# Cross-attention block followed by a quantized gated feed-forward, with layer norms

A Trainium2 kernel in raw Bass, and a series of changes to it. Each change is traced through the code, then its result is given.

The kernel works on 32 tiles of 128 rows; in slot `s` tile `s+3` is loaded and the stages of tiles `s+2` down to `s-2` run side by side. Each engine has its own instruction stream: a few unrolled slots, a `Fori` loop over four slots at a time, and unrolled slots at the end. The sync engine loads, stacks and stores, the pool engine normalizes and scales, the scalar engine does exponentials, tanh and PSUM evacuation, the vector engine does statistics and maxima, and the tensor engine does matmuls and transposes. Tiles are loaded with heads interleaved over the partitions, so that partition `4j+h` holds row `j` of head `h`, and buffers rotate through rings of four or two. All ordering between engines comes from counting semaphores whose thresholds are a fixed number of increments per tile; `passed` is raised after some looped waits and nothing waits on it.

## The reference

~~~python
import numpy as np
import jax
import jax.numpy as jnp
def _softmax(x, axis=-1):
    return jax.nn.softmax(x, axis=axis)
def _gelu(x):
    return jax.nn.gelu(x, approximate=True)
def _silu(x):
    return jax.nn.silu(x)
def _sigmoid(x):
    return jax.nn.sigmoid(x)
def _layernorm(x, axis=-1, eps=1e-05):
    m = jnp.mean(x, axis=axis, keepdims=True)
    v = jnp.var(x, axis=axis, keepdims=True)
    return (x - m) / jnp.sqrt(v + eps)
def _scatter_add(tgt, idx, src, axis=0):
    return tgt.at[idx].add(src)
def _segment_sum(src, seg, n):
    return jax.ops.segment_sum(src, seg, n)
kernel_name = 'mk_xattn_ffn_d1_seqx_r4_92d52c'
def setup_inputs(seed: int=0):
    np.random.seed(seed)
    _w = jnp.asarray
    def _rec_inputs():
        import jax
        import jax.numpy as jnp
        _rk = jax.random.key(seed)
        x = 7.22e-05 + 1 * jax.random.normal(jax.random.fold_in(_rk, 1), (16, 256, 512), jnp.float32)
        _lenS = 256 - jax.random.randint(jax.random.fold_in(_rk, 7), (16,), 0, max(1, 256 // 4) + 1, jnp.int32)
        _lenS2 = 256 - jax.random.randint(jax.random.fold_in(_rk, 8), (16,), 0, max(1, 256 // 4) + 1, jnp.int32)
        _ctx_2048P = jax.random.normal(jax.random.fold_in(_rk, 11), (16, 16, 512), jnp.float32)
        _ctx_2048c = jax.random.dirichlet(jax.random.fold_in(_rk, 511), 0.3 * jnp.ones((16,), jnp.float32), (16, 256))
        _ctx_2048t = jnp.einsum('bsk,bkd->bsd', _ctx_2048c, _ctx_2048P)
        _ctx_2048t = _ctx_2048t * jax.lax.rsqrt(jnp.mean(jnp.square(_ctx_2048t)) + 1e-12) * 0.953939
        ctx_2048 = 4.13588e-05 + 0.999923 * (_ctx_2048t + 0.3 * jax.random.normal(jax.random.fold_in(_rk, 611), (16, 256, 512), jnp.float32))
        return (x, ctx_2048)
    x, ctx_2048 = _rec_inputs()
    def _L0_xattn_setup():
        import jax, jax.numpy as jnp
        import numpy as np
        N_HEAD = 8
        key = jax.random.key(seed)
        k1, k2, k3 = jax.random.split(key, 3)
        b, d, m = (4, 256, 512)
        c, n = (256, 512)
        q = jax.random.normal(k1, (b, d, m), dtype=jnp.float32)
        k = jax.random.normal(k2, (d // d * b, d, n), dtype=jnp.float32).reshape(b, d, n)
        v = jax.random.normal(k3, (b, c, n), dtype=jnp.float32)
        return {'q': q, 'k': k, 'v': v}
    _L0_xattn_all = _L0_xattn_setup()
    _L0_xattn_in = {k: v for k, v in _L0_xattn_all.items() if k in ()}
    del _L0_xattn_all
    def _L0_ffn_setup():
        import jax, jax.numpy as jnp
        import numpy as np
        D_MODEL = 512
        D_FF = 2048
        def _act_quant(x):
            scale = 127.0 / jnp.clip(jnp.max(jnp.abs(x), axis=-1, keepdims=True), 1e-05)
            xq = jnp.clip(jnp.round(x * scale), -128.0, 127.0) / scale
            return x + jax.lax.stop_gradient(xq - x)
        def _weight_quant(w):
            scale = 1.0 / jnp.clip(jnp.mean(jnp.abs(w)), 1e-05)
            wq = jnp.clip(jnp.round(w * scale), -1.0, 1.0) / scale
            return w + jax.lax.stop_gradient(wq - w)
        def _bitlinear(x, w):
            return jnp.einsum('bsd,fd->bsf', _act_quant(x), _weight_quant(w))
        key = jax.random.key(seed)
        k_x, k_w1, k_w2 = jax.random.split(key, 3)
        x = jax.random.normal(k_x, (4, 1024, D_MODEL), dtype=jnp.float32)
        W1 = jax.random.normal(k_w1, (D_FF, D_MODEL), dtype=jnp.float32) / np.sqrt(D_MODEL)
        W2 = jax.random.normal(k_w2, (D_MODEL, D_FF), dtype=jnp.float32) / np.sqrt(D_FF)
        return {'x': x, 'W1': W1, 'W2': W2}
    _L0_ffn_all = _L0_ffn_setup()
    _L0_ffn_in = {k: v for k, v in _L0_ffn_all.items() if k in ('W1', 'W2')}
    del _L0_ffn_all
    return {'x': x, 'ctx_2048': ctx_2048, 'L0_ffn_W1': _L0_ffn_in['W1'], 'L0_ffn_W2': _L0_ffn_in['W2']}
def reference(x, ctx_2048, L0_ffn_W1, L0_ffn_W2):
    import jax
    import jax.numpy as jnp
    def _L0_xattn_ref(q, k, v):
        import jax, jax.numpy as jnp
        import numpy as np
        N_HEAD = 8
        b, d, m = q.shape
        c = v.shape[1]
        h = N_HEAD
        qh = q.reshape(b * h, d // h, m)
        kh = k.reshape(b * h, d // h, -1)
        vh = v.reshape(b * h, c // h, -1)
        scale = 1.0 / jnp.sqrt(jnp.asarray(d // h, dtype=q.dtype))
        qk = jnp.einsum('bdm,bdn->bmn', qh, kh) * scale
        sm = jax.nn.softmax(qk, axis=-1)
        ret = jnp.einsum('bmn,bcn->bcm', sm, vh)
        return ret.reshape(b, c, m)
    def _L0_ffn_ref(x, W1, W2):
        import jax, jax.numpy as jnp
        import numpy as np
        D_MODEL = 512
        D_FF = 2048
        def _act_quant(x):
            scale = 127.0 / jnp.clip(jnp.max(jnp.abs(x), axis=-1, keepdims=True), 1e-05)
            xq = jnp.clip(jnp.round(x * scale), -128.0, 127.0) / scale
            return x + jax.lax.stop_gradient(xq - x)
        def _weight_quant(w):
            scale = 1.0 / jnp.clip(jnp.mean(jnp.abs(w)), 1e-05)
            wq = jnp.clip(jnp.round(w * scale), -1.0, 1.0) / scale
            return w + jax.lax.stop_gradient(wq - w)
        def _bitlinear(x, w):
            return jnp.einsum('bsd,fd->bsf', _act_quant(x), _weight_quant(w))
        h = jax.nn.silu(_bitlinear(x, W1))
        return _bitlinear(h, W2)
    x = x + _L0_xattn_ref(_layernorm(x, axis=-1), ctx_2048, ctx_2048)
    x = x + _L0_ffn_ref(_layernorm(x, axis=-1), L0_ffn_W1, L0_ffn_W2)
    return x
_drawn_inputs = setup_inputs
def setup_inputs(seed=0):
    import zlib
    import numpy as np
    out = dict(_drawn_inputs(seed))
    spreads = {}
    factors = {}
    for name, (base, spread) in spreads.items():
        noise = np.random.default_rng([zlib.crc32(name.encode()), seed]).standard_normal(out[name].shape)
        drawn = base * np.exp(spread * noise) if base else spread * noise
        out[name] = jnp.asarray(drawn.astype(out[name].dtype))
    for name, factor in factors.items():
        out[name] = (out[name] * factor).astype(out[name].dtype)
    return out
~~~

## The kernel

This version passes the check below.

~~~python
import concourse.bass as bass
from concourse import mybir
from contextlib import ExitStack
B, S, D = 16, 256, 512
HEADS = 8
DH = S // HEADS
F = 2048
P = 128
TILES = B * S // P
TH = P // DH
NC = D // P
UNITS = NC * TH
FC = F // D
FG = F // P
RING = 4
STACK = 16 * 3
EPS = 1e-5
MAGIC = 12582912.0
LEVELS = 127.0
SCALE = DH ** -0.5
REDUCE_MAX = bass.bass_isa.ReduceOp.max
REDUCE_ADD = bass.bass_isa.ReduceOp.add
class Slot:
    def __init__(self, i, b, looped):
        self.i, self.b, self.looped = i, b, looped
    def has(self, off):
        return self.looped or 0 <= RING * self.i + self.b + off < TILES
    def at(self, per_tile, off, more):
        return self.i * (RING * per_tile) + (per_tile * (self.b + off) + more)
    def lap(self, off, each):
        return self.i * each + each * ((self.b + off) // RING + 1)
    def ring(self, off):
        return (self.b + off) % RING
def wait(engine, sem, slot, per_tile, off, more):
    value = slot.at(per_tile, off, more)
    if slot.looped or value > 0:
        engine.wait_ge(sem, value)
def wait_alone(engine, sem, slot, per_tile, off, more, passed):
    wait(engine, sem, slot, per_tile, off, more)
    if slot.looped:
        engine.sem_inc(passed, 1)
def build(nc, x, ctx_in, w1, w2, out):
    f32 = mybir.dt.float32
    f16 = mybir.dt.float16
    ALU = mybir.AluOpType
    ACT = mybir.ActivationFunctionType
    AX = mybir.AxisListType
    x_t = x.rearrange("b (t p) d -> (b t) p d", p=P)
    xi_t = x.rearrange("b (t h j) d -> (b t) j h d", h=TH, j=DH)
    ci_t = ctx_in.rearrange("b (t h j) d -> (b t) j h d", h=TH, j=DH)
    o_t = out.rearrange("b (t p) d -> (b t) p d", p=P)
    w1_v = w1.rearrange("(g p) d -> p g d", p=P)
    w2_v = w2.rearrange("(g p) f -> p g f", p=P)
    stack = ExitStack()
    with stack:
        def sb(name, shape, dt):
            return stack.enter_context(nc.sbuf_tensor(name, shape, dt))
        def pb(name, shape, dt):
            return stack.enter_context(nc.psum_tensor(name, shape, dt))
        def sem(name):
            return stack.enter_context(nc.semaphore(name))
        xs = sb("xs", [P, RING, D], f32)
        xr = sb("xr", [P, 2, D], f32)
        cs = sb("cs", [P, RING, D], f32)
        xn = sb("xn", [P, 2, D], f32)
        qh = sb("qh", [P, 2, D], f16)
        ql = sb("ql", [P, 2, D], f16)
        kh = sb("kh", [P, 2, D], f16)
        kl = sb("kl", [P, 2, D], f16)
        ks = sb("ks", [P, RING, TH, D], f16)
        qs = sb("qs", [P, RING, TH, D], f16)
        vt = sb("vt", [P, 2, NC, P], f32)
        probs = sb("probs", [P, 2, TH, D], f32)
        pvs = sb("pvs", [P, 2, D], f32)
        dns = sb("dns", [P, 2, D], f32)
        rden = sb("rden", [P, D], f32)
        att = sb("att", [P, 2, D], f32)
        x1 = sb("x1", [P, RING, D], f32)
        xn2 = sb("xn2", [P, D], f32)
        xqm = sb("xqm", [P, D], f32)
        xqt = sb("xqt", [P, NC, P], f16)
        th = sb("th", [P, 2, D], f32)
        hu = sb("hu", [P, F], f32)
        hqt = sb("hqt", [P, FG, P], f16)
        ys = sb("ys", [P, 2, D], f32)
        wraw = sb("wraw", [P, F * D // P], f32)
        w1t = sb("w1t", [P, NC, F], f16)
        w2t = sb("w2t", [P, FG, D], f16)
        mx = sb("mx", [P, RING, UNITS], f32)
        cparts = sb("cparts", [P, RING, 2, UNITS], f16)
        crow = sb("crow", [2 * UNITS, 2, P], f16)
        bn1 = sb("bn1", [P, RING, 6], f32)
        mv1 = sb("mv1", [P, RING, 2], f32)
        sm1 = sb("sm1", [P, RING, 8], f32)
        bn2 = sb("bn2", [P, RING, 6], f32)
        mv2 = sb("mv2", [P, RING, 2], f32)
        sm2 = sb("sm2", [P, RING, 8], f32)
        hmx = sb("hmx", [P, RING, FC], f32)
        sm3 = sb("sm3", [P, RING, 8], f32)
        wst = sb("wst", [P, 2, 12], f32)
        half = sb("half", [P, 1], f32)
        ones = sb("ones", [P, DH], f32)
        idf = sb("idf", [P, P], f32)
        idh = sb("idh", [P, P], f16)
        NEGMU, VEPS, RSTD, GABS, GALL, GC, INVG, ESC = range(8)
        AM, AMC, RQ, SQ, HZ = range(3, 8)
        HMAX, HS, HR, QS, FO = range(5)
        st = [pb(f"st{k}", [P, D], f32) for k in range(2)]
        mxp = [pb(f"mxp{k}", [P, D], f32) for k in range(2)]
        pv = pb("pv", [P, D], f32)
        dn = pb("dn", [P, D], f32)
        bank_a = pb("bank_a", [P, D], f32)
        bank_b = pb("bank_b", [P, D], f32)
        x_loaded = [sem(f"x_loaded{r}") for r in range(RING)]
        c_loaded = [sem(f"c_loaded{r}") for r in range(RING)]
        xr_loaded = [sem(f"xr_loaded{r}") for r in range(2)]
        k_stacked = [sem(f"k_stacked{r}") for r in range(RING)]
        q_stacked = [sem(f"q_stacked{r}") for r in range(RING)]
        c_stacked = [sem(f"c_stacked{r}") for r in range(RING)]
        y_stored = [sem(f"y_stored{r}") for r in range(2)]
        consts = sem("consts")
        consts0 = sem("consts0")
        passed = sem("passed")
        ln1 = sem("ln1")
        LN1 = 9
        ln1p = sem("ln1p")
        kh_done = sem("kh_done")
        qh_done = sem("qh_done")
        mx_done = sem("mx_done")
        max_done = sem("max_done")
        cpart_done = sem("cpart_done")
        ct_done = sem("ct_done")
        ct_evac = sem("ct_evac")
        vt_done = sem("vt_done")
        vt_evac = sem("vt_evac")
        st_done = sem("st_done")
        exp_done = sem("exp_done")
        pv_done = sem("pv_done")
        pv_evac = sem("pv_evac")
        ln2 = sem("ln2")
        LN2 = 14
        ln2p = sem("ln2p")
        xqt_done = sem("xqt_done")
        xqt_evac = sem("xqt_evac")
        f1_done = sem("f1_done")
        tanh_done = sem("tanh_done")
        gate_done = sem("gate_done")
        hmax = sem("hmax")
        HM = 9
        hq_done = sem("hq_done")
        ht_done = sem("ht_done")
        ht_evac = sem("ht_evac")
        f2_done = sem("f2_done")
        y_done = sem("y_done")
        w_loaded = [sem(f"w_loaded{k}") for k in range(2)]
        w_abs = sem("w_abs")
        w_step = sem("w_step")
        WS = 7
        w_sum = sem("w_sum")
        w_t = sem("w_t")
        w_evac = sem("w_evac")
        block = stack.enter_context(nc.Block())
        @block.sync
        def _(sp):
            def load(slot, off):
                r = slot.ring(off)
                wait_alone(sp, vt_evac, slot, 1, off - RING, 1, passed)
                t = slot.at(1, off, 0)
                sp.dma_start(xs[:, r, :], xi_t[t, :, :, :]).then_inc(x_loaded[r], 16)
                sp.dma_start(cs[:, r, :], ci_t[t, :, :, :]).then_inc(c_loaded[r], 16)
            def run(slot, loads=True):
                if slot.has(2):
                    r, k = slot.ring(2), slot.ring(2) % 2
                    wait_alone(sp, st_done, slot, UNITS, 2 - RING, UNITS, passed)
                    wait(sp, ln1, slot, LN1, 2, 9)
                    for g, part in enumerate((kh, kl, kh)):
                        sp.dma_start(ks[DH * g:DH * (g + 1), r, :, :], part[:, k, :]).then_inc(k_stacked[r], 16)
                    wait(sp, ln1p, slot, 4, 2, 4)
                    for g, part in enumerate((qh, qh, ql)):
                        sp.dma_start(qs[DH * g:DH * (g + 1), r, :, :], part[:, k, :]).then_inc(q_stacked[r], 16)
                if slot.has(3) and loads:
                    load(slot, 3)
                if slot.has(0):
                    k = slot.ring(0) % 2
                    wait_alone(sp, ln2p, slot, 4, -2, 1, passed)
                    sp.dma_start(xr[:, k, :], x_t[slot.at(1, 0, 0), :, :]).then_inc(xr_loaded[k], 16)
                if slot.has(1):
                    r, k = slot.ring(1), slot.ring(1) % 2
                    wait(sp, ct_evac, slot, 1, 1, 1)
                    sp.dma_start(qs[3 * DH:3 * DH + 2, r, :, :].rearrange("o h m -> o (h m)"), crow[:, k, :]).then_inc(c_stacked[r], 16)
                if slot.has(-2):
                    wait_alone(sp, y_done, slot, 1, -2, 1, passed)
                    sp.dma_start(o_t[slot.at(1, -2, 0), :, :], ys[:, slot.ring(-2) % 2, :]).then_inc(y_stored[slot.ring(-2) % 2], 16)
            for r in range(2):
                sp.sem_inc(y_stored[r], 16)
            first = Slot(0, -3, False)
            load(first, 3)
            load(first, 4)
            sp.dma_start(wraw[:, :].rearrange("p (g d) -> p g d", d=D), w1_v).then_inc(w_loaded[0], 16)
            run(Slot(0, -2, False), loads=False)
            run(Slot(0, -1, False))
            sp.wait_ge(w_t, 16)
            sp.dma_start(wraw[:, :].rearrange("p (g f) -> p g f", f=F), w2_v).then_inc(w_loaded[1], 16)
            run(Slot(0, 0, False))
            run(Slot(0, 1, False))
            LOOPS = 6
            with sp.Fori(0, LOOPS) as i:
                for b in range(2, 2 + RING):
                    run(Slot(i, b, True))
            for s in range(2 + LOOPS * RING, TILES + 2):
                run(Slot(LOOPS, s - LOOPS * RING, False))
            for r in range(2):
                sp.wait_ge(y_stored[r], 16 * (TILES // 2 + 1))
        @block.gpsimd
        def _(pool):
            pool.memset(idf[:, :], 0.0).then_inc(consts0, 1)
            pool.memset(idh[:, :], 0.0).then_inc(consts0, 1)
            pool.memset(ones[:, :], 1.0).then_inc(consts, 1)
            pool.memset(half[:, :], -0.5).then_inc(consts, 1)
            pool.wait_ge(consts0, 2)
            for m in (idf, idh):
                pool.affine_select(out=m[:, :], in_=m[:, :], compare_op=ALU.not_equal, fill=1.0,
                                   base=0, pattern=[[-1, P]], channel_multiplier=1).then_inc(consts, 1)
            pool.wait_ge(consts, 4)
            pool.memset(ks[3 * DH:P, :, :, :], -1.0).then_inc(consts, 1)
            pool.wait_ge(consts, 5)
            def run(slot):
                if slot.has(2):
                    r, k = slot.ring(2), slot.ring(2) % 2
                    sm = sm1[:, r, :]
                    wait_alone(pool, ln1, slot, LN1, 2, 2, passed)
                    pool.partition_all_reduce(sm[:, GALL:GALL + 1], sm[:, GABS:GABS + 1], P, REDUCE_MAX).then_inc(ln1p, 1)
                    wait(pool, ln1, slot, LN1, 2, 5)
                    pool.tensor_tensor(sm[:, RSTD:RSTD + 1], sm[:, VEPS:VEPS + 1], half[:, :], ALU.pow).then_inc(ln1p, 1)
                    wait(pool, ln1p, slot, 4, 2, 2)
                    wait_alone(pool, qh_done, slot, 1, 0, 1, passed)
                    pool.tensor_scalar(xn[:, k, :], xs[:, r, :], sm[:, NEGMU:NEGMU + 1], sm[:, RSTD:RSTD + 1],
                                       ALU.add, ALU.mult).then_inc(ln1p, 1)
                if slot.has(-2):
                    r = slot.ring(-2)
                    wait_alone(pool, hmax, slot, HM, -2, 8, passed)
                    for g in range(FC):
                        pool.tensor_scalar(hu[:, g * D:(g + 1) * D], hu[:, g * D:(g + 1) * D], sm3[:, r, QS:QS + 1], MAGIC,
                                           ALU.mult, ALU.add).then_inc(hq_done, 1)
                if slot.has(2):
                    r, k = slot.ring(2), slot.ring(2) % 2
                    wait(pool, qh_done, slot, 1, 2, 1)
                    if slot.looped or slot.has(0):
                        pool.wait_ge(q_stacked[slot.ring(0)], slot.lap(0, STACK))
                    pool.tensor_tensor(ql[:, k, :], xn[:, k, :], qh[:, k, :], ALU.subtract).then_inc(ln1p, 1)
                if slot.has(-1):
                    r = slot.ring(-1)
                    sm = sm2[:, r, :]
                    wait(pool, ln2, slot, LN2, -1, 5)
                    pool.wait_ge(xr_loaded[r % 2], slot.i * 32 + 16 * ((slot.b - 1) // 2 + 1))
                    pool.tensor_tensor(x1[:, r, :], att[:, r % 2, :], xr[:, r % 2, :], ALU.add).then_inc(ln2p, 1)
                    wait(pool, ln2, slot, LN2, -1, 9)
                    pool.tensor_tensor(sm[:, RSTD:RSTD + 1], sm[:, VEPS:VEPS + 1], half[:, :], ALU.pow).then_inc(ln2p, 1)
                    wait_alone(pool, ln2p, slot, 4, -1, 2, passed)
                    pool.tensor_scalar(xn2[:, :], x1[:, r, :], sm[:, NEGMU:NEGMU + 1], sm[:, RSTD:RSTD + 1],
                                       ALU.add, ALU.mult).then_inc(ln2p, 1)
                    wait(pool, ln2, slot, LN2, -1, 13)
                    wait_alone(pool, xqt_done, slot, 1, -2, 1, passed)
                    pool.tensor_scalar(xqm[:, :], xn2[:, :], sm[:, SQ:SQ + 1], MAGIC, ALU.mult, ALU.add).then_inc(ln2p, 1)
            run(Slot(0, -2, False))
            run(Slot(0, -1, False))
            for k in range(2):
                pool.wait_ge(w_step, WS * k + 1)
                pool.partition_all_reduce(wst[:, k, 5:6], wst[:, k, 4:5], P, REDUCE_ADD).then_inc(w_sum, 1)
            run(Slot(0, 0, False))
            run(Slot(0, 1, False))
            with pool.Fori(0, 7) as i:
                for b in range(2, 2 + RING):
                    run(Slot(i, b, True))
            for s in range(30, TILES + 2):
                run(Slot(7, s - 28, False))
        @block.scalar
        def _(act):
            def exp(slot, u):
                c, h = divmod(u, TH)
                r = slot.ring(0)
                if u == 0:
                    wait(act, ln1, slot, LN1, 0, 8)
                if h == 0:
                    wait(act, pv_done, slot, NC, 0, c - 1)
                wait(act, st_done, slot, UNITS, 0, u + 1)
                act.activation(probs[:, c % 2, h, :], st[u % 2][:, :], ACT.Exp, scale=sm1[:, r, ESC:ESC + 1]).then_inc(exp_done, 1)
            def run(slot):
                for u in range(UNITS):
                    if slot.has(0):
                        exp(slot, u)
                    if slot.has(-1) and u == 2:
                        k = slot.ring(-1) % 2
                        wait(act, pv_done, slot, NC, -1, NC)
                        act.copy(pvs[:, k, :], pv[:, :]).then_inc(pv_evac, 1)
                        act.copy(dns[:, k, :], dn[:, :]).then_inc(pv_evac, 1)
                    if slot.has(2) and u == 3:
                        r, k = slot.ring(2), slot.ring(2) % 2
                        if slot.has(0):
                            act.wait_ge(k_stacked[slot.ring(0)], slot.lap(0, STACK))
                        wait(act, ln1, slot, LN1, 2, 7)
                        act.activation(kh[:, k, :], cs[:, r, :], ACT.Copy, scale=sm1[:, r, INVG:INVG + 1]).then_inc(kh_done, 1)
                    if slot.has(2) and u == 4:
                        k = slot.ring(2) % 2
                        if slot.has(0):
                            act.wait_ge(q_stacked[slot.ring(0)], slot.lap(0, STACK))
                        wait(act, ln1p, slot, 4, 2, 3)
                        act.copy(qh[:, k, :], xn[:, k, :]).then_inc(qh_done, 1)
                    if slot.has(-2) and 3 <= u < 3 + FC:
                        g = u - 3
                        wait(act, ht_done, slot, FC, -2, g + 1)
                        act.activation(hqt[:, NC * g:NC * (g + 1), :], bank_a[:, :].rearrange("p (c t) -> p c t", t=P),
                                       ACT.Copy, bias=-MAGIC).then_inc(ht_evac, 1)
                    if slot.has(1) and u == 7:
                        k = slot.ring(1) % 2
                        wait(act, vt_done, slot, 1, 1, 1)
                        wait(act, pv_done, slot, NC, -1, NC)
                        act.copy(vt[:, k, :, :], bank_a[:, :].rearrange("p (c t) -> p c t", t=P)).then_inc(vt_evac, 1)
                    if slot.has(1) and u == 9:
                        k = slot.ring(1) % 2
                        wait(act, ct_done, slot, 1, 1, 1)
                        if slot.has(-1):
                            act.wait_ge(c_stacked[slot.ring(-1)], slot.lap(-1, 16))
                        act.copy(crow[:, k, :], bank_a[0:2 * UNITS, 0:P // 2].bitcast(f16)).then_inc(ct_evac, 1)
                    if slot.has(-1) and u == 10:
                        wait(act, xqt_done, slot, 1, -1, 1)
                        act.activation(xqt[:, :, :], bank_a[:, :].rearrange("p (c t) -> p c t", t=P),
                                       ACT.Copy, bias=-MAGIC).then_inc(xqt_evac, 1)
                    if slot.has(-1) and 11 <= u < 11 + FC:
                        fc = u - 11
                        bank = (bank_b, bank_a)[fc % 2]
                        wait(act, f1_done, slot, FC, -1, fc + 1)
                        wait(act, gate_done, slot, FC, -1, fc - 1)
                        if fc == 0:
                            wait(act, ln2, slot, LN2, -1, 14)
                        act.activation(th[:, fc % 2, :], bank[:, :], ACT.Tanh,
                                       scale=sm2[:, slot.ring(-1), HZ:HZ + 1]).then_inc(tanh_done, 1)
            run(Slot(0, -2, False))
            run(Slot(0, -1, False))
            for k in range(2):
                act.wait_ge(w_loaded[k], 16)
                for q in range(4):
                    if q + 4 * k:
                        act.wait_ge(w_abs, q + 4 * k)
                    act.activation(hu[:, :], wraw[:, q * F:(q + 1) * F], ACT.Abs,
                                   accum_out=wst[:, k, q:q + 1]).then_inc(w_abs, 1)
                for g in range(16):
                    bank = (bank_a, bank_b)[g % 2]
                    act.wait_ge(w_t, 16 * k + g + 1)
                    dst = w1t[:, :, g * P:(g + 1) * P] if k == 0 else w2t[:, g, :].rearrange("p (c t) -> p c t", t=P)
                    act.activation(dst, bank[:, :].rearrange("p (c t) -> p c t", t=P), ACT.Copy, bias=-MAGIC).then_inc(w_evac, 1)
            run(Slot(0, 0, False))
            run(Slot(0, 1, False))
            with act.Fori(0, 7) as i:
                for b in range(2, 2 + RING):
                    run(Slot(i, b, True))
            for s in range(30, TILES + 2):
                run(Slot(7, s - 28, False))
        @block.vector
        def _(dve):
            def prepare(slot):
                r = slot.ring(2)
                sm = sm1[:, r, :]
                dve.wait_ge(x_loaded[r], slot.lap(2, 16))
                dve.bn_stats(bn1[:, r, :], xs[:, r, :]).then_inc(ln1, 1)
                dve.wait_ge(c_loaded[r], slot.lap(2, 16))
                dve.tensor_reduce(out=sm[:, GABS:GABS + 1], in_=cs[:, r, :], axis=AX.X, op=ALU.max,
                                  apply_absolute_value=True).then_inc(ln1, 1)
                wait_alone(dve, ln1, slot, LN1, 2, 1, passed)
                dve.bn_aggr(mv1[:, r, :], bn1[:, r, :]).then_inc(ln1, 1)
                wait(dve, ln1, slot, LN1, 2, 3)
                dve.tensor_scalar(sm[:, NEGMU:NEGMU + 1], mv1[:, r, 0:1], -1.0, None, ALU.mult).then_inc(ln1, 1)
                dve.tensor_scalar(sm[:, VEPS:VEPS + 1], mv1[:, r, 1:2], EPS, None, ALU.add).then_inc(ln1, 1)
            def key_scale(slot):
                r = slot.ring(2)
                sm = sm1[:, r, :]
                wait(dve, ln1p, slot, 4, 2, 1)
                dve.tensor_scalar(sm[:, GC:GC + 1], sm[:, GALL:GALL + 1], 1e-30, None, ALU.max).then_inc(ln1, 1)
                wait(dve, ln1, slot, LN1, 2, 6)
                dve.reciprocal(sm[:, INVG:INVG + 1], sm[:, GC:GC + 1]).then_inc(ln1, 1)
                dve.tensor_scalar(sm[:, ESC:ESC + 1], sm[:, GC:GC + 1], SCALE, None, ALU.mult).then_inc(ln1, 1)
            def key_low(slot):
                r, k = slot.ring(2), slot.ring(2) % 2
                wait(dve, kh_done, slot, 1, 2, 1)
                dve.scalar_tensor_tensor(out=kl[:, k, :], in0=cs[:, r, :], scalar=sm1[:, r, INVG:INVG + 1],
                                         in1=kh[:, k, :], op0=ALU.mult, op1=ALU.subtract).then_inc(ln1, 1)
            def maximum(slot, u):
                off, m = (1, u + 8) if u < 8 else (2, u - 8)
                if not slot.has(off):
                    return
                wait(dve, mx_done, slot, UNITS, off, m + 1)
                c, h = divmod(m, TH)
                dve.reduce_max(mx[:, slot.ring(off), NC * h + c:NC * h + c + 1], mxp[u % 2][:, :], axis=AX.X).then_inc(max_done, 1)
            def maximum_parts(slot):
                r = slot.ring(1)
                wait(dve, max_done, slot, UNITS, 1, UNITS)
                dve.tensor_copy(cparts[:, r, 0, :], mx[:, r, :]).then_inc(cpart_done, 1)
                wait(dve, cpart_done, slot, 2, 1, 1)
                dve.tensor_tensor(cparts[:, r, 1, :], mx[:, r, :], cparts[:, r, 0, :], ALU.subtract).then_inc(cpart_done, 1)
            def invert(slot, q):
                k = slot.ring(-1) % 2
                w = slice(q * P, (q + 1) * P)
                wait(dve, pv_evac, slot, 2, -1, 2)
                dve.reciprocal(rden[:, w], dns[:, k, w]).then_inc(ln2, 1)
            def attend(slot):
                k = slot.ring(-1) % 2
                wait(dve, ln2, slot, LN2, -1, 4)
                dve.tensor_tensor(att[:, k, :], pvs[:, k, :], rden[:, :], ALU.mult).then_inc(ln2, 1)
            def norm2(slot):
                r = slot.ring(-1)
                sm = sm2[:, r, :]
                wait(dve, ln2p, slot, 4, -1, 1)
                dve.bn_stats(bn2[:, r, :], x1[:, r, :]).then_inc(ln2, 1)
                wait_alone(dve, ln2, slot, LN2, -1, 6, passed)
                dve.bn_aggr(mv2[:, r, :], bn2[:, r, :]).then_inc(ln2, 1)
                wait(dve, ln2, slot, LN2, -1, 7)
                dve.tensor_scalar(sm[:, NEGMU:NEGMU + 1], mv2[:, r, 0:1], -1.0, None, ALU.mult).then_inc(ln2, 1)
                dve.tensor_scalar(sm[:, VEPS:VEPS + 1], mv2[:, r, 1:2], EPS, None, ALU.add).then_inc(ln2, 1)
            def scale2(slot):
                r = slot.ring(-1)
                sm = sm2[:, r, :]
                wait(dve, ln2p, slot, 4, -1, 3)
                dve.tensor_reduce(out=sm[:, AM:AM + 1], in_=xn2[:, :], axis=AX.X, op=ALU.max,
                                  apply_absolute_value=True).then_inc(ln2, 1)
                wait(dve, ln2, slot, LN2, -1, 10)
                dve.tensor_scalar(sm[:, AMC:AMC + 1], sm[:, AM:AM + 1], 1e-5, None, ALU.max).then_inc(ln2, 1)
                wait(dve, ln2, slot, LN2, -1, 11)
                dve.reciprocal(sm[:, RQ:RQ + 1], sm[:, AMC:AMC + 1]).then_inc(ln2, 1)
                wait(dve, ln2, slot, LN2, -1, 12)
                dve.tensor_scalar(sm[:, SQ:SQ + 1], sm[:, RQ:RQ + 1], LEVELS, None, ALU.mult).then_inc(ln2, 1)
                dve.tensor_scalar(sm[:, HZ:HZ + 1], sm[:, AMC:AMC + 1], wst[:, 0, 8:9], None, ALU.mult).then_inc(ln2, 1)
            def gate(slot, fc):
                r = slot.ring(-1)
                bank = (bank_b, bank_a)[fc % 2]
                w = slice(fc * D, (fc + 1) * D)
                wait(dve, tanh_done, slot, FC, -1, fc + 1)
                wait(dve, ht_done, slot, FC, -2, fc + 1)
                dve.scalar_tensor_tensor(out=hu[:, w], in0=th[:, fc % 2, :], scalar=1.0, in1=bank[:, :],
                                         op0=ALU.add, op1=ALU.mult).then_inc(gate_done, 1)
            def hidden_max(slot, fc):
                wait(dve, gate_done, slot, FC, -1, fc + 1)
                dve.tensor_reduce(out=hmx[:, slot.ring(-1), fc:fc + 1], in_=hu[:, fc * D:(fc + 1) * D], axis=AX.X, op=ALU.max,
                                  apply_absolute_value=True).then_inc(hmax, 1)
            def hidden_scale(slot, off):
                r = slot.ring(off)
                sm = sm3[:, r, :]
                hz = sm2[:, r, HZ:HZ + 1]
                wait(dve, hmax, slot, HM, off, 4)
                dve.tensor_reduce(out=sm[:, HMAX:HMAX + 1], in_=hmx[:, r, :], axis=AX.X, op=ALU.max).then_inc(hmax, 1)
                wait(dve, hmax, slot, HM, off, 5)
                dve.tensor_scalar(sm[:, HS:HS + 1], sm[:, HMAX:HMAX + 1], hz, 1e-5, ALU.mult, ALU.max).then_inc(hmax, 1)
                wait(dve, hmax, slot, HM, off, 6)
                dve.reciprocal(sm[:, HR:HR + 1], sm[:, HS:HS + 1]).then_inc(hmax, 1)
                wait(dve, hmax, slot, HM, off, 7)
                dve.tensor_scalar(sm[:, QS:QS + 1], sm[:, HR:HR + 1], LEVELS, hz, ALU.mult, ALU.mult).then_inc(hmax, 1)
                dve.tensor_scalar(sm[:, FO:FO + 1], sm[:, HS:HS + 1], wst[:, 1, 8:9], None, ALU.mult).then_inc(hmax, 1)
            def finish(slot):
                r, k = slot.ring(-2), slot.ring(-2) % 2
                wait(dve, f2_done, slot, FC, -2, FC)
                wait(dve, hmax, slot, HM, -2, 9)
                dve.wait_ge(y_stored[k], slot.i * 32 + 16 * ((slot.b - 2) // 2 + 1))
                dve.scalar_tensor_tensor(out=ys[:, k, :], in0=bank_b[:, :], scalar=sm3[:, r, FO:FO + 1],
                                         in1=x1[:, r, :], op0=ALU.mult, op1=ALU.add).then_inc(y_done, 1)
            def run(slot):
                for u in range(UNITS):
                    maximum(slot, u)
                    if u == 0 and slot.has(-2):
                        hidden_scale(slot, -2)
                    if u == 0 and slot.has(2):
                        prepare(slot)
                    if u == 1 and slot.has(2):
                        key_scale(slot)
                    if u in (3, 4) and slot.has(-1):
                        invert(slot, 2 * (u - 3))
                        invert(slot, 2 * (u - 3) + 1)
                    if u == 4 and slot.has(2):
                        key_low(slot)
                    if u == 5 and slot.has(-1):
                        attend(slot)
                    if u == 7 and slot.has(-1):
                        norm2(slot)
                    if u == 8 and slot.has(1):
                        maximum_parts(slot)
                    if u == 8 and slot.has(-2):
                        finish(slot)
                    if u == 9 and slot.has(-1):
                        scale2(slot)
                    if 12 <= u < 12 + FC and slot.has(-1):
                        gate(slot, u - 12)
                        hidden_max(slot, u - 12)
            run(Slot(0, -2, False))
            run(Slot(0, -1, False))
            for k in range(2):
                n = [WS * k]
                def step(ins):
                    n[0] += 1
                    ins.then_inc(w_step, 1)
                dve.wait_ge(w_abs, 4 * (k + 1))
                w = wst[:, k, :]
                step(dve.tensor_reduce(out=w[:, 4:5], in_=w[:, 0:4], axis=AX.X, op=ALU.add))
                dve.wait_ge(w_sum, k + 1)
                step(dve.tensor_scalar(w[:, 6:7], w[:, 5:6], 1.0 / (F * D), 1e-5, ALU.mult, ALU.max))
                dve.wait_ge(w_step, n[0])
                step(dve.reciprocal(w[:, 7:8], w[:, 6:7]))
                step(dve.tensor_scalar(w[:, 8:9], w[:, 6:7], (0.5 if k == 0 else 1.0) / LEVELS, None, ALU.mult))
                dve.wait_ge(w_step, n[0])
                step(dve.tensor_scalar(wraw[:, :], wraw[:, :], w[:, 7:8], 1.0, ALU.mult, ALU.min))
                dve.wait_ge(w_step, n[0])
                step(dve.tensor_scalar(wraw[:, :], wraw[:, :], -1.0, MAGIC, ALU.max, ALU.add))
                dve.memset(w[:, 9:10], 0.0).then_inc(w_step, 1)
            run(Slot(0, 0, False))
            run(Slot(0, 1, False))
            with dve.Fori(0, 7) as i:
                for b in range(2, 2 + RING):
                    run(Slot(i, b, True))
            for s in range(30, TILES + 2):
                run(Slot(7, s - 28, False))
        @block.tensor
        def _(pe):
            pe.wait_ge(consts, 5)
            def scores(slot, u):
                c, h = divmod(u, TH)
                r = slot.ring(0)
                if u == 0:
                    pe.wait_ge(c_stacked[r], slot.lap(0, 16))
                wait(pe, exp_done, slot, UNITS, 0, u - 1)
                pe.matmul(st[u % 2][:, :], ks[0:3 * DH + 2, r, h, c * P:(c + 1) * P], qs[0:3 * DH + 2, r, h, :],
                          start=True, stop=True).then_inc(st_done, 1)
            def maxima(slot, u):
                off, m = (1, u + 8) if u < 8 else (2, u - 8)
                if not slot.has(off):
                    return
                c, h = divmod(m, TH)
                r = slot.ring(off)
                if m == 0:
                    pe.wait_ge(k_stacked[r], slot.lap(off, STACK))
                    pe.wait_ge(q_stacked[r], slot.lap(off, STACK))
                wait(pe, max_done, slot, UNITS, off, m - 1)
                pe.matmul(mxp[u % 2][:, :], qs[0:3 * DH, r, h, c * P:(c + 1) * P], ks[0:3 * DH, r, h, :],
                          start=True, stop=True).then_inc(mx_done, 1)
            def values(slot, off, c):
                k = slot.ring(off) % 2
                wait(pe, exp_done, slot, UNITS, off, TH * (c + 1))
                if c == 0:
                    wait(pe, vt_evac, slot, 1, off, 1)
                    wait(pe, pv_evac, slot, 2, off, 0)
                for h in range(TH):
                    pe.matmul(pv[DH * h:DH * (h + 1), :], vt[:, k, c, h:P:TH], probs[:, c % 2, h, :],
                              start=(c == 0), stop=(c == NC - 1), skip_group_check=True)
                for h in range(TH):
                    last = pe.matmul(dn[DH * h:DH * (h + 1), :], ones[:, :], probs[:, c % 2, h, :],
                                     start=(c == 0), stop=(c == NC - 1), skip_group_check=True)
                last.then_inc(pv_done, 1)
            def hidden_transpose(slot, g):
                wait(pe, hq_done, slot, FC, -2, g + 1)
                if g == 0:
                    wait(pe, gate_done, slot, FC, -2, FC)
                else:
                    wait(pe, ht_evac, slot, FC, -2, g)
                for j in range(NC):
                    last = pe.transpose(bank_a[:, j * P:(j + 1) * P], hu[:, (NC * g + j) * P:(NC * g + j + 1) * P], idf[:, :])
                last.then_inc(ht_done, 1)
            def second(slot, g):
                wait(pe, ht_evac, slot, FC, -2, g + 1)
                for j in range(NC):
                    f = NC * g + j
                    last = pe.matmul(bank_b[:, :], hqt[:, f, :], w2t[:, f, :], start=(f == 0), stop=(f == FG - 1))
                last.then_inc(f2_done, 1)
            def values_transpose(slot):
                r = slot.ring(1)
                pe.wait_ge(c_loaded[r], slot.lap(1, 16))
                if slot.has(-2):
                    wait(pe, ht_evac, slot, FC, -2, FC)
                elif slot.has(0):
                    wait(pe, ct_evac, slot, 1, 0, 1)
                if slot.has(-1) and not slot.has(-2):
                    wait(pe, xqt_evac, slot, 1, -2, 1)
                for j in range(NC):
                    last = pe.transpose(bank_a[:, j * P:(j + 1) * P], cs[:, r, j * P:(j + 1) * P], idf[:, :])
                last.then_inc(vt_done, 1)
            def maxima_transpose(slot):
                wait(pe, cpart_done, slot, 2, 1, 2)
                wait(pe, vt_evac, slot, 1, 1, 1)
                pe.transpose(bank_a[0:2 * UNITS, 0:P // 2].bitcast(f16), cparts[:, slot.ring(1), :, :].rearrange("p a b -> p (a b)"),
                             idh[:, :]).then_inc(ct_done, 1)
            def tokens_transpose(slot):
                wait(pe, ln2p, slot, 4, -1, 4)
                if slot.has(1):
                    wait(pe, ct_evac, slot, 1, 1, 1)
                elif slot.has(-2):
                    wait(pe, ht_evac, slot, FC, -2, FC)
                for j in range(NC):
                    last = pe.transpose(bank_a[:, j * P:(j + 1) * P], xqm[:, j * P:(j + 1) * P], idf[:, :])
                last.then_inc(xqt_done, 1)
            def first(slot, fc):
                bank = (bank_b, bank_a)[fc % 2]
                if fc == 0:
                    wait(pe, xqt_evac, slot, 1, -1, 1)
                    if slot.has(-2):
                        wait(pe, y_done, slot, 1, -2, 1)
                if fc >= 2:
                    wait(pe, gate_done, slot, FC, -1, fc - 1)
                for j in range(NC):
                    last = pe.matmul(bank[:, :], xqt[:, j, :], w1t[:, j, fc * D:(fc + 1) * D], start=(j == 0), stop=(j == NC - 1))
                last.then_inc(f1_done, 1)
            def run(slot):
                for u in range(UNITS):
                    if slot.has(0):
                        scores(slot, u)
                    maxima(slot, u)
                    if u == 1 and slot.has(-1):
                        values(slot, -1, NC - 1)
                    if u in (5, 9, 13) and slot.has(0):
                        values(slot, 0, (u - 5) // 4)
                    if slot.has(-2):
                        if 3 <= u < 3 + FC:
                            hidden_transpose(slot, u - 3)
                        if 4 <= u < 4 + FC:
                            second(slot, u - 4)
                    if u == 7 and slot.has(1):
                        values_transpose(slot)
                    if u == 9 and slot.has(1):
                        maxima_transpose(slot)
                    if slot.has(-1):
                        if u == 10:
                            tokens_transpose(slot)
                        if 11 <= u < 11 + FC:
                            first(slot, u - 11)
            run(Slot(0, -2, False))
            run(Slot(0, -1, False))
            for k in range(2):
                pe.wait_ge(w_step, WS * k + 6)
                for g in range(16):
                    n = 16 * k + g
                    bank = (bank_a, bank_b)[g % 2]
                    if n >= 2:
                        pe.wait_ge(w_evac, n - 1)
                    for j in range(NC):
                        src = wraw[:, g * D + j * P:g * D + (j + 1) * P] if k == 0 else wraw[:, j * F + g * P:j * F + (g + 1) * P]
                        last = pe.transpose(bank[:, j * P:(j + 1) * P], src, idf[:, :])
                    last.then_inc(w_t, 1)
            pe.wait_ge(w_evac, 32)
            run(Slot(0, 0, False))
            run(Slot(0, 1, False))
            with pe.Fori(0, 7) as i:
                for b in range(2, 2 + RING):
                    run(Slot(i, b, True))
            for s in range(30, TILES + 2):
                run(Slot(7, s - 28, False))
def kernel(x, ctx_2048, L0_ffn_W1, L0_ffn_W2):
    import numpy as np
    import concourse.bacc as bacc
    from concourse.bass_utils import run_bass_kernel_spmd
    nc = bacc.Bacc("TRN2", target_bir_lowering=False, num_devices=1)
    arrays, args = {}, []
    for name, a in (("x", x), ("ctx", ctx_2048), ("w1", L0_ffn_W1), ("w2", L0_ffn_W2)):
        arrays[name] = np.ascontiguousarray(a)
        args.append(nc.dram_tensor(name, a.shape, mybir.dt.from_np(arrays[name].dtype), kind="ExternalInput").ap())
    args.append(nc.dram_tensor("out", x.shape, mybir.dt.float32, kind="ExternalOutput").ap())
    build(nc, *args)
    return run_bass_kernel_spmd(nc, [arrays], core_ids=[0]).results[0]["out"]
~~~

## The check

Each version is built for the chip and then run in the instruction-level simulator with its race detector on. The run must end, and the outputs must be finite and agree with the reference within bounds. A version can fail by a data race (a PSUM bank conflict among them), a semaphore race, a deadlock, NaN or inf, wrong values, a read of memory that it has not written, or a refusal by the build. The simulator fills memory that was never written with NaN and refuses most reads of bytes that still belong to an earlier tile.

## Change 1, to the kernel above

~~~diff
--- before.py
+++ after.py
@@ -366,7 +366,7 @@
                 dve.wait_ge(c_loaded[r], slot.lap(2, 16))
                 dve.tensor_reduce(out=sm[:, GABS:GABS + 1], in_=cs[:, r, :], axis=AX.X, op=ALU.max,
                                   apply_absolute_value=True).then_inc(ln1, 1)
-                wait_alone(dve, ln1, slot, LN1, 2, 1, passed)
+                wait_alone(dve, ln1, slot, LN1, 2, 1, consts)
                 dve.bn_aggr(mv1[:, r, :], bn1[:, r, :]).then_inc(ln1, 1)
                 wait(dve, ln1, slot, LN1, 2, 3)
                 dve.tensor_scalar(sm[:, NEGMU:NEGMU + 1], mv1[:, r, 0:1], -1.0, None, ALU.mult).then_inc(ln1, 1)
@@ -411,7 +411,7 @@
                 sm = sm2[:, r, :]
                 wait(dve, ln2p, slot, 4, -1, 1)
                 dve.bn_stats(bn2[:, r, :], x1[:, r, :]).then_inc(ln2, 1)
-                wait_alone(dve, ln2, slot, LN2, -1, 6, passed)
+                wait_alone(dve, ln2, slot, LN2, -1, 6, consts)
                 dve.bn_aggr(mv2[:, r, :], bn2[:, r, :]).then_inc(ln2, 1)
                 wait(dve, ln2, slot, LN2, -1, 7)
                 dve.tensor_scalar(sm[:, NEGMU:NEGMU + 1], mv2[:, r, 0:1], -1.0, None, ALU.mult).then_inc(ln2, 1)
~~~

In the vector engine's `prepare` and `norm2`, the increment that `wait_alone` issues after its wait in looped slots goes to `consts` instead of `passed`. Two things are to be checked: whether every wait on `consts` is met by the setup increments alone and ordered safely against the vector engine's new ones, and whether `bn_aggr` stays held behind its `ln1` or `ln2` wait.

Setup on the pool engine raises `consts` five times: two memsets, two `affine_select` calls, the memset of `ks`. The waits on it are 4 and 5 on the pool engine and 5 at the top of the tensor engine's stream. The vector engine adds two per looped slot, 56 over 28 slots. In `run(Slot(0, -2, False))`, which is not looped, `key_scale` waits for `ln1p` at 1, raised only below `pool.wait_ge(consts, 5)`, and `maximum` waits for `mx_done` at 1, raised only below `pe.wait_ge(consts, 5)`. All three waits have therefore passed on setup increments before the first new one is issued.

Inside `wait_alone` the `wait` line stands ahead of `engine.sem_inc(passed, 1)`, and the last argument only names what is raised. For tile t the thresholds stay 9t+1 on `ln1`, where `bn_stats` is the first of nine, and 14t+6 on `ln2`, where `bn_stats` follows four `invert` and one `attend`. `bn_aggr` comes behind that wait in the vector engine's strict FIFO queue, so `bn1` and `bn2` are written when it reads them.

Verdict: it passes the check.

Result: the version passed the check.

## Change 2, to the kernel above

~~~diff
--- before.py
+++ after.py
@@ -545,7 +545,7 @@
                     wait(pe, vt_evac, slot, 1, off, 1)
                     wait(pe, pv_evac, slot, 2, off, 0)
                 for h in range(TH):
-                    pe.matmul(pv[DH * h:DH * (h + 1), :], vt[:, k, c, h:P:TH], probs[:, c % 2, h, :],
+                    pe.matmul(pv[DH * h:DH * (h + 1), :], vt[:, k, c, DH * h:DH * (h + 1)], probs[:, c % 2, h, :],
                               start=(c == 0), stop=(c == NC - 1), skip_group_check=True)
                 for h in range(TH):
                     last = pe.matmul(dn[DH * h:DH * (h + 1), :], ones[:, :], probs[:, c % 2, h, :],
@@ -647,6 +647,8 @@
                     run(Slot(i, b, True))
             for s in range(30, TILES + 2):
                 run(Slot(7, s - 28, False))
+import concourse.bass_isa as _isa
+REDUCE_MAX, REDUCE_ADD = _isa.ReduceOp.max, _isa.ReduceOp.add
 def kernel(x, ctx_2048, L0_ffn_W1, L0_ffn_W2):
     import numpy as np
     import concourse.bacc as bacc
~~~

In `values`, the stationary slice of `vt` becomes the contiguous columns `DH * h:DH * (h + 1)` instead of `h:P:TH`, and `REDUCE_MAX` and `REDUCE_ADD` are bound again after `build`. Two things are to be checked: whether those columns hold head `h`'s context rows as `ci_t` loads them into `cs`, and whether the rebound names give the same reduce operations when `build` runs.

`ci_t` orders a tile as `j h d`, so partition 4j+h of `cs` holds context row 32h+j. `values_transpose` turns partitions into columns, and `vt[:, k, c, p]` is therefore partition p. The slice `h:P:TH` takes columns h, h+4, and so on, which are the 32 rows of head h in order. The slice `DH * h:DH * (h + 1)` takes partitions 32h to 32h+31: j from 8h to 8h+7, eight rows from each of the four heads. `probs[:, c % 2, h, :]` still belongs to head h alone, because the stacking DMAs split partitions as (j, h). Column p now supplies row 32(p%4)+p//4 to output row p, and the two agree only at p = 0 and p = 127.

`REDUCE_MAX` and `REDUCE_ADD` are module names that `build` looks up when `kernel` calls it, after the rebinding; they still name `ReduceOp.max` and `ReduceOp.add`. That place holds.

No wait or buffer changes, so the program ends, but 126 of every 128 rows of `pv`, and with them `att` and `x1`, are built from the wrong context rows.

Verdict: it gives wrong values.

Result: the version gave wrong values.

~~~text
output 0 (16, 256, 512): relative error 2.439e-01 (under 2e-2 is asked for); farthest at (11, 78, 372): 0.7077463865280151 for -2.3061821460723877
~~~

## Change 3, to the kernel above

~~~diff
--- before.py
+++ after.py
@@ -233,12 +233,12 @@
                     wait(pool, ln1, slot, LN1, 2, 5)
                     pool.tensor_tensor(sm[:, RSTD:RSTD + 1], sm[:, VEPS:VEPS + 1], half[:, :], ALU.pow).then_inc(ln1p, 1)
                     wait(pool, ln1p, slot, 4, 2, 2)
-                    wait_alone(pool, qh_done, slot, 1, 0, 1, passed)
+                    wait_alone(pool, qh_done, slot, 1, 0, 1, consts)
                     pool.tensor_scalar(xn[:, k, :], xs[:, r, :], sm[:, NEGMU:NEGMU + 1], sm[:, RSTD:RSTD + 1],
                                        ALU.add, ALU.mult).then_inc(ln1p, 1)
                 if slot.has(-2):
                     r = slot.ring(-2)
-                    wait_alone(pool, hmax, slot, HM, -2, 8, passed)
+                    wait_alone(pool, hmax, slot, HM, -2, 8, consts)
                     for g in range(FC):
                         pool.tensor_scalar(hu[:, g * D:(g + 1) * D], hu[:, g * D:(g + 1) * D], sm3[:, r, QS:QS + 1], MAGIC,
                                            ALU.mult, ALU.add).then_inc(hq_done, 1)
~~~

The pool engine's `wait_alone` calls on `qh_done` and `hmax` now increment `consts` rather than `passed` in looped slots. Two things are to be checked: whether every wait on `consts`, in the pool and tensor engines, is satisfied by the setup writes alone and ordered safely against the new increments, and whether the writes of `xn` and `hu` remain held by their waits.

The setup raises `consts` five times, all on the pool engine, which also waits for 4 and 5 itself; the tensor engine waits for 5. The new increments, two per looped slot, sit on the pool engine below its own two waits. Before its loop that engine runs `run(Slot(0, 1, False))`, where `wait(pool, ln2, slot, LN2, -1, 5)` needs `ln2` at 5. The fifth increment is `attend`, behind four `invert`, behind `pv_evac` at 2, behind `pv_done` at 4, which `values` raises below `pe.wait_ge(consts, 5)`. That wait has passed before any new increment exists.

`wait_alone` still runs `wait` first, with unchanged thresholds. Tile t writes the half of `xn` that tile t-2 used. `qh_done` at t-1 means the scalar engine's copies of tiles 0 to t-2 are done, and `ln1p` at 4t+2 covers tile t-2's `ql` subtraction, the other reader. For `hu`, `hmax` at 9t+8 comes after the four `hidden_max` reads and the write of `QS`, the eighth increment of nine. Both writes remain held.

Verdict: it passes the check.

Result: the version passed the check.

## Change 4, to the kernel above

~~~diff
--- before.py
+++ after.py
@@ -13,13 +13,11 @@
 FC = F // D
 FG = F // P
 RING = 4
-STACK = 16 * 3
+STACK = 16 * 3 * TH
 EPS = 1e-5
 MAGIC = 12582912.0
 LEVELS = 127.0
 SCALE = DH ** -0.5
-REDUCE_MAX = bass.bass_isa.ReduceOp.max
-REDUCE_ADD = bass.bass_isa.ReduceOp.add
 class Slot:
     def __init__(self, i, b, looped):
         self.i, self.b, self.looped = i, b, looped
@@ -46,8 +44,7 @@
     ACT = mybir.ActivationFunctionType
     AX = mybir.AxisListType
     x_t = x.rearrange("b (t p) d -> (b t) p d", p=P)
-    xi_t = x.rearrange("b (t h j) d -> (b t) j h d", h=TH, j=DH)
-    ci_t = ctx_in.rearrange("b (t h j) d -> (b t) j h d", h=TH, j=DH)
+    c_t = ctx_in.rearrange("b (t p) d -> (b t) p d", p=P)
     o_t = out.rearrange("b (t p) d -> (b t) p d", p=P)
     w1_v = w1.rearrange("(g p) d -> p g d", p=P)
     w2_v = w2.rearrange("(g p) f -> p g f", p=P)
@@ -60,7 +57,6 @@
         def sem(name):
             return stack.enter_context(nc.semaphore(name))
         xs = sb("xs", [P, RING, D], f32)
-        xr = sb("xr", [P, 2, D], f32)
         cs = sb("cs", [P, RING, D], f32)
         xn = sb("xn", [P, 2, D], f32)
         qh = sb("qh", [P, 2, D], f16)
@@ -164,30 +160,30 @@
         def _(sp):
             def load(slot, off):
                 r = slot.ring(off)
-                wait_alone(sp, vt_evac, slot, 1, off - RING, 1, passed)
+                wait_alone(sp, ln2p, slot, 4, off - RING, 1, passed)
                 t = slot.at(1, off, 0)
-                sp.dma_start(xs[:, r, :], xi_t[t, :, :, :]).then_inc(x_loaded[r], 16)
-                sp.dma_start(cs[:, r, :], ci_t[t, :, :, :]).then_inc(c_loaded[r], 16)
+                sp.dma_start(xs[:, r, :], x_t[t, :, :]).then_inc(x_loaded[r], 16)
+                sp.dma_start(cs[:, r, :], c_t[t, :, :]).then_inc(c_loaded[r], 16)
             def run(slot, loads=True):
                 if slot.has(2):
                     r, k = slot.ring(2), slot.ring(2) % 2
                     wait_alone(sp, st_done, slot, UNITS, 2 - RING, UNITS, passed)
                     wait(sp, ln1, slot, LN1, 2, 9)
                     for g, part in enumerate((kh, kl, kh)):
-                        sp.dma_start(ks[DH * g:DH * (g + 1), r, :, :], part[:, k, :]).then_inc(k_stacked[r], 16)
+                        for h in range(TH):
+                            sp.dma_start(ks[DH * g:DH * (g + 1), r, h, :], part[DH * h:DH * (h + 1), k, :]).then_inc(k_stacked[r], 16)
                     wait(sp, ln1p, slot, 4, 2, 4)
                     for g, part in enumerate((qh, qh, ql)):
-                        sp.dma_start(qs[DH * g:DH * (g + 1), r, :, :], part[:, k, :]).then_inc(q_stacked[r], 16)
+                        for h in range(TH):
+                            sp.dma_start(qs[DH * g:DH * (g + 1), r, h, :], part[DH * h:DH * (h + 1), k, :]).then_inc(q_stacked[r], 16)
                 if slot.has(3) and loads:
                     load(slot, 3)
-                if slot.has(0):
-                    k = slot.ring(0) % 2
-                    wait_alone(sp, ln2p, slot, 4, -2, 1, passed)
-                    sp.dma_start(xr[:, k, :], x_t[slot.at(1, 0, 0), :, :]).then_inc(xr_loaded[k], 16)
                 if slot.has(1):
                     r, k = slot.ring(1), slot.ring(1) % 2
                     wait(sp, ct_evac, slot, 1, 1, 1)
-                    sp.dma_start(qs[3 * DH:3 * DH + 2, r, :, :].rearrange("o h m -> o (h m)"), crow[:, k, :]).then_inc(c_stacked[r], 16)
+                    for part in range(2):
+                        sp.dma_start(qs[3 * DH + part:3 * DH + part + 1, r, :, :].rearrange("o h (c m) -> o (h c) m", m=P),
+                                     crow[UNITS * part:UNITS * (part + 1), k, :]).then_inc(c_stacked[r], 16)
                 if slot.has(-2):
                     wait_alone(sp, y_done, slot, 1, -2, 1, passed)
                     sp.dma_start(o_t[slot.at(1, -2, 0), :, :], ys[:, slot.ring(-2) % 2, :]).then_inc(y_stored[slot.ring(-2) % 2], 16)
@@ -252,8 +248,7 @@
                     r = slot.ring(-1)
                     sm = sm2[:, r, :]
                     wait(pool, ln2, slot, LN2, -1, 5)
-                    pool.wait_ge(xr_loaded[r % 2], slot.i * 32 + 16 * ((slot.b - 1) // 2 + 1))
-                    pool.tensor_tensor(x1[:, r, :], att[:, r % 2, :], xr[:, r % 2, :], ALU.add).then_inc(ln2p, 1)
+                    pool.tensor_tensor(x1[:, r, :], att[:, r % 2, :], xs[:, r, :], ALU.add).then_inc(ln2p, 1)
                     wait(pool, ln2, slot, LN2, -1, 9)
                     pool.tensor_tensor(sm[:, RSTD:RSTD + 1], sm[:, VEPS:VEPS + 1], half[:, :], ALU.pow).then_inc(ln2p, 1)
                     wait_alone(pool, ln2p, slot, 4, -1, 2, passed)
@@ -320,7 +315,7 @@
                         k = slot.ring(1) % 2
                         wait(act, ct_done, slot, 1, 1, 1)
                         if slot.has(-1):
-                            act.wait_ge(c_stacked[slot.ring(-1)], slot.lap(-1, 16))
+                            act.wait_ge(c_stacked[slot.ring(-1)], slot.lap(-1, 32))
                         act.copy(crow[:, k, :], bank_a[0:2 * UNITS, 0:P // 2].bitcast(f16)).then_inc(ct_evac, 1)
                     if slot.has(-1) and u == 10:
                         wait(act, xqt_done, slot, 1, -1, 1)
@@ -522,7 +517,7 @@
                 c, h = divmod(u, TH)
                 r = slot.ring(0)
                 if u == 0:
-                    pe.wait_ge(c_stacked[r], slot.lap(0, 16))
+                    pe.wait_ge(c_stacked[r], slot.lap(0, 32))
                 wait(pe, exp_done, slot, UNITS, 0, u - 1)
                 pe.matmul(st[u % 2][:, :], ks[0:3 * DH + 2, r, h, c * P:(c + 1) * P], qs[0:3 * DH + 2, r, h, :],
                           start=True, stop=True).then_inc(st_done, 1)
@@ -545,7 +540,7 @@
                     wait(pe, vt_evac, slot, 1, off, 1)
                     wait(pe, pv_evac, slot, 2, off, 0)
                 for h in range(TH):
-                    pe.matmul(pv[DH * h:DH * (h + 1), :], vt[:, k, c, h:P:TH], probs[:, c % 2, h, :],
+                    pe.matmul(pv[DH * h:DH * (h + 1), :], vt[:, k, c, DH * h:DH * (h + 1)], probs[:, c % 2, h, :],
                               start=(c == 0), stop=(c == NC - 1), skip_group_check=True)
                 for h in range(TH):
                     last = pe.matmul(dn[DH * h:DH * (h + 1), :], ones[:, :], probs[:, c % 2, h, :],
@@ -647,6 +642,8 @@
                     run(Slot(i, b, True))
             for s in range(30, TILES + 2):
                 run(Slot(7, s - 28, False))
+import concourse.bass_isa as _isa
+REDUCE_MAX, REDUCE_ADD = _isa.ReduceOp.max, _isa.ReduceOp.add
 def kernel(x, ctx_2048, L0_ffn_W1, L0_ffn_W2):
     import numpy as np
     import concourse.bacc as bacc
~~~

Tiles load in natural row order, the stacking DMAs are split per head or part, and `xr` is dropped so that `x1` adds `xs`, with `load` waiting on `ln2p`. Two things are to be checked: whether that `ln2p` wait follows every reader of the `xs` and `cs` slots being refilled, and whether `STACK` and the `c_stacked` thresholds equal the increments their DMAs make.

In slot s, `load` refills the ring slot of tile s-1 after `ln2p` reaches 4(s-1)+1, raised by the `x1` addition that reads `xs`. That addition waits for `attend`, which rests on `pv_evac` and `pv_done`. `values` needs `vt_evac`, so the transpose of `cs` is done, and `exp_done`, which leads back through `scores`, `c_stacked`, `ct_evac`, `cpart_done` and `max_done` to `maxima`. `maxima` needs both stacks, whose DMAs wait for `ln1` at 9 and `ln1p` at 4 per tile, after `bn_stats`, the `GABS` reduce, `kh`, `kl` and `xn`. The addition is the last reader of the `xs` slot and comes after every reader of the `cs` slot. The wait also ends: what the sync engine issues after it in slot s, the `crow` DMAs of tile s+1 and the store of tile s-2, is not needed by the addition of tile s-1.

Each stack takes three parts times four heads, 12 DMAs of 16, which is 192, and `STACK` is `16 * 3 * TH`, also 192. `c_stacked[r]` gets two DMAs, 32, and both its waits use `lap` with 32. Row 16·part+4h+c of `crow` meets position (h c) of the view.

Partition 32h+j now holds row j of head h, which the slices `DH * h:DH * (h + 1)` in stacking and `vt` select, and `xs` matches `att` row for row.

Verdict: it passes the check.

Result: the version passed the check.

## Change 5, on top of change 4

~~~diff
--- before.py
+++ after.py
@@ -109,7 +109,6 @@
         bank_b = pb("bank_b", [P, D], f32)
         x_loaded = [sem(f"x_loaded{r}") for r in range(RING)]
         c_loaded = [sem(f"c_loaded{r}") for r in range(RING)]
-        xr_loaded = [sem(f"xr_loaded{r}") for r in range(2)]
         k_stacked = [sem(f"k_stacked{r}") for r in range(RING)]
         q_stacked = [sem(f"q_stacked{r}") for r in range(RING)]
         c_stacked = [sem(f"c_stacked{r}") for r in range(RING)]
@@ -234,7 +233,7 @@
                                        ALU.add, ALU.mult).then_inc(ln1p, 1)
                 if slot.has(-2):
                     r = slot.ring(-2)
-                    wait_alone(pool, hmax, slot, HM, -2, 8, passed)
+                    wait_alone(pool, hmax, slot, HM, -2, 8, consts)
                     for g in range(FC):
                         pool.tensor_scalar(hu[:, g * D:(g + 1) * D], hu[:, g * D:(g + 1) * D], sm3[:, r, QS:QS + 1], MAGIC,
                                            ALU.mult, ALU.add).then_inc(hq_done, 1)
@@ -251,7 +250,7 @@
                     pool.tensor_tensor(x1[:, r, :], att[:, r % 2, :], xs[:, r, :], ALU.add).then_inc(ln2p, 1)
                     wait(pool, ln2, slot, LN2, -1, 9)
                     pool.tensor_tensor(sm[:, RSTD:RSTD + 1], sm[:, VEPS:VEPS + 1], half[:, :], ALU.pow).then_inc(ln2p, 1)
-                    wait_alone(pool, ln2p, slot, 4, -1, 2, passed)
+                    wait_alone(pool, ln2p, slot, 4, -1, 2, consts)
                     pool.tensor_scalar(xn2[:, :], x1[:, r, :], sm[:, NEGMU:NEGMU + 1], sm[:, RSTD:RSTD + 1],
                                        ALU.add, ALU.mult).then_inc(ln2p, 1)
                     wait(pool, ln2, slot, LN2, -1, 13)
~~~

The declaration of `xr_loaded` is removed, and the pool engine's `wait_alone` calls on `hmax` and on `ln2p` increment `consts` instead of `passed` in looped slots. Two things are to be checked: whether no remaining code refers to `xr_loaded`, and whether every wait on `consts` is met by the setup increments alone and ordered safely against the added ones.

In the version it starts from, the sync engine has no DMA into `xr`, and the pool engine adds `xs[:, r, :]` with no load wait of its own. `xr_loaded` appears there only in its declaration, so removing that line leaves no reference behind.

Setup raises `consts` to 5 on the pool engine, which waits for 4 and 5 before its first `run`; the added increments come later in that same stream. The tensor engine waits for 5 before any of its work. The first added increment belongs to looped slot 2 and stands behind `hmax` at 8 for tile 0. `hidden_max` raises `hmax` after `gate_done`, which follows `tanh_done`, which follows `f1_done`, raised by `first` below `pe.wait_ge(consts, 5)`. The `ln2p` increment comes later in the slot. All three waits have thus passed on the five setup increments.

The thresholds do not move. `hu` is rescaled after `hmax` reaches 9t+8, with `QS` written, and `xn2` is written after `ln2p` reaches 4t+2, with `RSTD` written.

Verdict: it passes the check.

Result: the version passed the check.

## Change 6, to the kernel above

~~~diff
--- before.py
+++ after.py
@@ -187,7 +187,9 @@
                 if slot.has(1):
                     r, k = slot.ring(1), slot.ring(1) % 2
                     wait(sp, ct_evac, slot, 1, 1, 1)
-                    sp.dma_start(qs[3 * DH:3 * DH + 2, r, :, :].rearrange("o h m -> o (h m)"), crow[:, k, :]).then_inc(c_stacked[r], 16)
+                    for part in range(2):
+                        sp.dma_start(qs[3 * DH + part:3 * DH + part + 1, r, :, :].rearrange("o h (c m) -> o (h c) m", m=P),
+                                     crow[UNITS * part:UNITS * (part + 1), k, :]).then_inc(c_stacked[r], 16)
                 if slot.has(-2):
                     wait_alone(sp, y_done, slot, 1, -2, 1, passed)
                     sp.dma_start(o_t[slot.at(1, -2, 0), :, :], ys[:, slot.ring(-2) % 2, :]).then_inc(y_stored[slot.ring(-2) % 2], 16)
~~~

The single DMA from `crow` into two rows of `qs` becomes two DMAs, one per part, each incrementing `c_stacked[r]` by 16. Two things are to be checked: whether the `(h c) m` view of each `qs` row receives the `UNITS` rows of `crow` in the order `mx` gave them, and whether the `c_stacked` waits in `scores` and before the `crow` copy require both DMAs.

`reduce_max` puts unit (c, h) at `NC * h + c` of `mx`, `cparts` holds part a of it at 16a+4h+c, and the transpose makes that the row of `crow`. The new view `o (h c) m` of one `qs` row walks h, then c, then 128 columns, so the 16 rows from `UNITS * part` land in the same order. That place holds.

Each tile now adds 32 to `c_stacked[r]`, 16 from each DMA. `scores` still waits for `slot.lap(0, 16)`, which is 16 for any tile of the first four. The Trainium skill's "DMA: Bandwidth & Descriptors" says completions of two DMAs in flight on one semaphore can fill each other's count, so 16 does not tell which one landed. The matmul reads rows 0 to 97 of `qs`; row 97, the low part of the maximum, may still be unwritten when the tensor engine starts.

The scalar engine's `slot.lap(-1, 16)` before the `crow` copy has the same fault and can let `crow` be overwritten under the second DMA. It stands at u == 9 with tile `s-1`, behind the wait of `scores` at u == 0, so the semaphore race arises at `scores` first.

Verdict: it fails with a semaphore race.

Result: the version failed with a semaphore race.

~~~text
SemaphoreRace: PE (I-3224) waits for semaphore $119 c_stacked1 >= 16, which can be met by SP (I-94) (incremented it to 16) and also by SP (I-95) (incremented it to 32): on hardware the wait may pass after either.
~~~
